# A change to a kernel

A Trainium2 kernel in raw Bass. Each change is traced through the code before it is run; then its result is given, and at the end why.

## The inputs

From the reference program:

~~~python
kernel_name = 'mk_perceiver_d1_seqx_r2_a6c956'
~~~

The reference program's inputs, by name, type and shape:

~~~text
x: float32 [8, 64, 512]
ctx_1024: float32 [8, 1601, 512]
L0_xattn_Wq: float32 [512, 512]
L0_xattn_bq: float32 [512]
L0_xattn_Wk: float32 [512, 512]
L0_xattn_bk: float32 [512]
L0_xattn_Wv: float32 [512, 512]
L0_xattn_bv: float32 [512]
L0_xattn_ln_gamma: float32 [512]
L0_xattn_ln_beta: float32 [512]
L0_attn_q_weight: float32 [512, 16, 32]
L0_attn_v_weight: float32 [512, 16, 32]
L0_attn_out_w: float32 [512, 512]
L0_attn_out_b: float32 [512]
L0_ffn_w_q: float32 [512, 512]
L0_ffn_w_k: float32 [512, 512]
L0_ffn_w_gate: float32 [512, 64]
L0_ffn_value_experts: float32 [8, 8, 512, 64]
L0_ffn_output_experts: float32 [8, 8, 64, 512]
~~~

## The kernel

This version passes the check below. Parts that the changes do not touch are left out, as marked.

~~~python
from contextlib import ExitStack
from math import sqrt
import concourse.bass as bass
from concourse import mybir
F32 = mybir.dt.float32
F32R = mybir.dt.float32r
BF16 = mybir.dt.bfloat16
ALU = mybir.AluOpType
ACT = mybir.ActivationFunctionType
AX_X = mybir.AxisListType.X
P = 128
MASKED = -1e30
LN_EPS = 1e-5
def perceiver_block(nc, a, out):
    B, S, D = a["x"].shape
    T = a["ctx_1024"].shape[1]
    N = B * S
    KC = D // P
    NT = N // P
# ... lines 20 to 24 left out
    D1 = D // H1
# ... lines 26 to 28 left out
    NG = S // 16
    INV1 = 1.0 / sqrt(D1)
# ... lines 31 to 33 left out
    assert (N, D, KC, NT, CH, NG) == (512, 512, 4, 4, 3, 4) and 0 < REM < P
    with ExitStack() as ctx:
# ... lines 36 to 43 left out
        xn = sb("xn", [P, NT, D])
        qT = sb("qT", [P, KC, N])
# ... lines 46 to 59 left out
        headmask = sb("headmask", [P, P])
        samepos = sb("samepos", [P, 8])
        apart = sb("apart", [P, 8], BF16)
        sqb = sb("sqb", [P, KC, NG, 4])
        rowrec = sb("rowrec", [P, KC, 4 * NG])
        causal = sb("causal", [P, 4 * P], BF16)
        neghalf = sb("neghalf", [P, S])
        cb = sb("cb", [P, KC, P])
# ... lines 68 to 94 left out
        vv = sxf[:, 0:NG * H1 * (D1 + 1)].rearrange("p (g h d) -> p g h d", g=NG, h=H1)
        vals = sxf[:, 0:NT * D].rearrange("p (i h e) -> p i h e", i=NT, h=H2)
        gmT = sxf[0:H2 * NE, 3136:3136 + N]
        oT = xn
        gate_rep = [wk, g32]
        o_buf = [mb, qT]
# ... lines 101 to 109 left out
        ps = ctx.enter_context(nc.psum_tensor("ps", [P, 8, 512], F32))
        acc, mir = ps[:, 0:3, :], ps[:, 3:6, :]
        bank = [ps[:, n, :] for n in range(8)]
        ld_x, ld_qv, ld_wq, ld_wv, ld_wk, ld_par = (sem(s) for s in ("ld_x", "ld_qv", "ld_wq", "ld_wv", "ld_wk", "ld_par"))
        ld_ctx = [sem(f"ld_ctx{c}") for c in range(CH + 1)]
        ld_first = sem("ld_first")
        first_hi, first_lo = sem("first_hi"), sem("first_lo")
        ld_bk, ld_bv, ld_wv2, ld_wg = (sem(s) for s in ("ld_bk", "ld_bv", "ld_wv2", "ld_wg"))
        ld_w = [sem("ld_w0"), sem("ld_w1")]
        consts, bfconst = sem("consts"), sem("bfconst")
        c_mm, c_done, ld_bq = sem("c_mm"), sem("c_done"), sem("ld_bq")
        s_stats, s_aggr, s_var, s_rstd, s_norm = (
            [sem(f"{s}{n}") for n in range(4)] for s in ("s_stats", "s_aggr", "s_var", "s_rstd", "s_norm"))
        xT_mm, xT_hi, xT_lo = sem("xT_mm"), sem("xT_hi"), sem("xT_lo")
        w_hi, w_lo = sem("w_hi"), sem("w_lo")
        q_mm, q_done = sem("q_mm"), sem("q_done")
        ctx_hi, ctx_lo, ctx_sum, sum_out = (sem(s) for s in ("ctx_hi", "ctx_lo", "ctx_sum", "sum_out"))
        gram_mm, cr_act, cr_dve, g_up, mir_mm, g_add, gt_mm, gh_done, gl_done = (
            sem(s) for s in ("gram_mm", "cr_act", "cr_dve", "g_up", "mir_mm", "g_add", "gt_mm", "gh_done", "gl_done"))
        m_mm, m_done, kv_mm, kv_done = (sem(s) for s in ("m_mm", "m_done", "kv_mm", "kv_done"))
        half_ones, s_mm, srow_done, sT_mm, s_done, r_mm, pick_done = (
            sem(s) for s in ("half_ones", "s_mm", "srow_done", "sT_mm", "s_done", "r_mm", "pick_done"))
        bk_near, rk_near, rv_sum, right_near, rb_done, r2_mm, r2_done = (
            sem(s) for s in ("bk_near", "rk_near", "rv_sum", "right_near", "rb_done", "r2_mm", "r2_done"))
        att_mm, y_done, xb_done, z_done, x1_done, ob_done = (
            sem(s) for s in ("att_mm", "y_done", "xb_done", "z_done", "x1_done", "ob_done"))
        qq_done, vv_mm, vv_done, samepos_done = (sem(s) for s in ("qq_done", "vv_mm", "vv_done", "samepos_done"))
        d_mm, d_add, d_exp, sqb_mm, sqb_done, d_rec, nv_mm, nv_done, vv_ones = (
            sem(s) for s in ("d_mm", "d_add", "d_exp", "sqb_mm", "sqb_done", "d_rec", "nv_mm", "nv_done", "vv_ones"))
        lg_mm, mx_done, nm_done, e_done, eT_mm, eT_done = (
            sem(s) for s in ("lg_mm", "mx_done", "nm_done", "e_done", "eT_mm", "eT_done"))
        pT_mm, pT_hi, pT_lo, op_mm, x2_done = (sem(s) for s in ("pT_mm", "pT_hi", "pT_lo", "op_mm", "x2_done"))
        k_done, wg_hi_done, wg_lo_done, gl_mm, gT_done, gl2_mm, ge_done, g_step, gm_done = (
            sem(s) for s in ("k_done", "wg_hi_done", "wg_lo_done", "gl_mm", "gT_done", "gl2_mm", "ge_done", "g_step", "gm_done"))
        gmT_mm, gmT_done, gm_stored = (sem(s) for s in ("gmT_mm", "gmT_done", "gm_stored"))
        ld_rep = [sem("ld_rep0"), sem("ld_rep1")]
        v_zero, v_mm, v_gated, v_added = (sem(s) for s in ("v_zero", "v_mm", "v_gated", "v_added"))
        e_rec, e_scaled, num_mm, oT_done = (sem(s) for s in ("e_rec", "e_scaled", "num_mm", "oT_done"))
        o_mul, o_hi, o_lo, out_mm, fin, st_out = (sem(s) for s in ("o_mul", "o_hi", "o_lo", "out_mm", "fin", "st_out"))
        block = ctx.enter_context(nc.Block())
        W_Q1, W_OUT, W_Q2, W_K2, W_VE, W_OE = 0, 1, 2, 3, 4, 4 + NE
        w_fixed = [a["qw"], a["owT"], a["wq2"], a["wk2"]]
        def blocks(w):
            return w.rearrange("(k p) n -> p k n", p=P)
        def half(h):
            return slice(4 * h, 4 * h + 4)
        def parts(e):
            return NT * (e + 1) if e < 2 else 2 * NT + e - 1
        def of_tile(i):
            return slice(i * P, (i + 1) * P)
        def num_tile(i):
            return bank[i][:, :].rearrange("p (k n) -> p k n", n=P)
        def chunk(c):
            return (slice(ROWS * c, ROWS * c + ROWS), P) if c < CH else (slice(CH * ROWS, CH * ROWS + 1), REM)
        def upper(t, bank_step):
            return t[:, 0:3 * bank_step].rearrange("p (m n) -> p m n", m=3)[:, :, 0:3 * P]
        def last_block(t):
            return t[:, 15 * P:16 * P]
        def lower(t):
            return t[:, P:16 * P].rearrange("p (m n) -> p m n", m=3)[:, :, 2 * P:4 * P]
        def xT_bank(n, k):
            return (6 + k % 2, (1, 2, 4, 5)[k], k)[n]
        def pair_base(n, h):
            return KC * (2 * n - 1) + KC * h
        def q2_bank(c):
            return bank[(7, 6, 4, 5)[c]]
# ... lines 176 to 182 stand in the diff
            return t[D1 * j:D1 * j + D1, D1 * c:D1 * c + D1]
        def by_head_of(t):
            return t.rearrange("p (c j d) -> p c j d", j=4, d=D1)
        def spread_heads(t):
            return t[:, 0:P].rearrange("p (c d) -> p c d", d=D1).unsqueeze(2).broadcast_to([P, KC, 4, D1])
        near_heads = headmask[:, :].rearrange("p (j d) -> p j d", d=D1).unsqueeze(1).broadcast_to([P, KC, 4, D1])
        def right_of(b):
            return raw[0:64, 4 + b, :] if b < B - 1 else psum_tmp[0:64, :]
        def rank2_bank(b):
            return bank[(1, 2, 0, 4, 1, 2, 4)[b]]
        def by_tile(t):
            return t.rearrange("p (c j d) -> p c j d", j=4, d=D1)
        def near4(rows):
            return hm4[rows, :].unsqueeze(1).unsqueeze(3).broadcast_to([rows.stop - rows.start, KC, 4, D1])
        def pair(n):
            return slice(2 * P * n, 2 * P * n + 2 * P)
        def near_heads_of(c):
            return kv[:, 2 * c:2 * c + 2, :].rearrange("p k n -> p (k n)")
        def near_bank(j):
            return (1, 2, 4, 5)[j]
        def num_bank(c, g):
            return ((0, 3), (6, 7), (1, 2), (4, 5))[c][g // 2]
        def num_heads(c):
            pairs = ps[:, 0:4:3, :] if c == 0 else ps[:, num_bank(c, 0):num_bank(c, 0) + 2, :]
            return pairs[:, :, 0:8 * (D1 + 1)].rearrange("p k (h d) -> p k h d", d=D1 + 1)
        def turn_bank(c):
            return bank[(0, 3, 1, 2)[c]]
        def natural(t):
            return t.rearrange("p (t s q) -> p s t q", t=B, q=8)
        def grouped(t):
            return t.rearrange("p (s t q) -> p s t q", t=B, q=8)
        def out_bank(i):
            return bank[(7, 6, 4, 5)[i]]
        def three(pe, dst, wh, wl, xh, xl, first, last):
            pe.matmul(dst, wh, xh, start=first, stop=False)
            pe.matmul(dst, wh, xl, start=False, stop=False)
            return pe.matmul(dst, wl, xh, start=False, stop=last)
        @block.sync
        def _(sp):
            def load_ctx(b, c):
                r, k = chunk(c)
                if c < CH:
                    src = a["ctx_1024"][b, c * P * ROWS:(c + 1) * P * ROWS, :].rearrange("(p r) d -> p r d", r=ROWS)
                else:
                    src = a["ctx_1024"][b, CH * P * ROWS:T, :].rearrange("p (r d) -> p r d", r=1)
                sp.dma_start(raw[0:k, r, :], src).then_inc(ld_ctx[c], 16)
            for t in (0, 2):
                sp.dma_start(raw[:, t:t + 2, :], a["ctx_1024"][0, 0:P * ROWS, :].rearrange("(p r) d -> p r d", r=ROWS)[:, t:t + 2, :]
                             ).then_inc(ld_ctx[0] if t else ld_first, 16)
            load_ctx(0, 1)
            sp.dma_start(xres[:, :, :], a["x"].rearrange("b s d -> (b s) d").rearrange("(i p) d -> p i d", p=P)).then_inc(ld_x, 16)
            load_ctx(0, 2)
            load_ctx(0, 3)
            sp.dma_start(mb[:, :, :], blocks(a["WqT"])).then_inc(ld_wq, 16)
            sp.dma_start(kv[:, 0:4, :], blocks(a["qw"])).then_inc(ld_qv, 16)
            sp.dma_start(kv[:, 4:8, :], blocks(a["vw"])).then_inc(ld_qv, 16)
            sp.dma_start(wv_raw, blocks(a["WvT"])).then_inc(ld_wv, 16)
            sp.dma_start(bq[:, :], a["bq"].rearrange("(k p) -> p k", p=P), allow_slow_non_contiguous=True).then_inc(ld_bq, 16)
            def next_ctx(b, c):
                sp.wait_ge(ctx_sum, b * NADD + (SUMMED[c] - NADD))
                load_ctx(b, c)
            next_ctx(1, 0)
            next_ctx(1, 1)
# ... lines 246 to 298 left out
        def _(pool):
            pool.memset(ident[:, :], 0.0).then_inc(consts, 1)
            pool.memset(identb[:, :], 0.0).then_inc(consts, 1)
            pool.memset(headmask[:, :], 1.0).then_inc(consts, 1)
# ... lines 303 to 316 left out
            hm = headmask[:, :].rearrange("p (h d) -> p h d", d=D1)
            pool.affine_select(out=hm, in_=hm, compare_op=ALU.is_ge, fill=0.0, base=0,
                               pattern=[[-D1, 4], [0, D1]], channel_multiplier=1).then_inc(consts, 1)
            pool.wait_ge(consts, 10 + NE)
            pool.affine_select(out=hm, in_=hm, compare_op=ALU.is_ge, fill=0.0, base=D1 - 1,
                               pattern=[[D1, 4], [0, D1]], channel_multiplier=-1).then_inc(consts, 1)
# ... lines 323 to 391 left out
        def _(act):
            def xT_high(n, ks=range(KC)):
                for k in ks:
                    act.wait_ge(xT_mm, KC * (n + n // 2) + k + 1)
                    act.activation(gh[:, k, :], bank[xT_bank(n, k)][:, :], ACT.Copy).then_inc(xT_hi, 1)
            def ctx_high(b, c, first):
# ... lines 398 to 401 left out
                act.activation(hi[0:k, r, :], raw[0:k, r, :], ACT.Copy).then_inc(ctx_hi, 1)
            def first_high(c, t):
# ... lines 404 to 408 left out
                act.activation(hi[:, r, :], raw[:, r, :], ACT.Copy).then_inc(first_hi if t < ROWS - 1 else ctx_hi, 1)
            def cross_rows(b):
# ... lines 411 to 413 left out
                for m in range(2):
                    act.activation(cross[:, m, :], bank[3 + m][:, :], ACT.Copy).then_inc(cr_act, 1)
                if isinstance(b, int) and b == B - 1:
                    act.wait_ge(s_mm, 1)
                    act.activation(srow, bank[7][:, :], ACT.Copy).then_inc(srow_done, 1)
# ... lines 419 to 422 left out
            def upper_copy():
                act.activation(upper(g32f, 5 * P), acc[:, :, 0:3 * P], ACT.Copy).then_inc(g_up, 1)
                act.activation(last_block(g32f), acc[:, 2, 3 * P:4 * P], ACT.Copy).then_inc(g_up, 1)
            def gh_high(b):
# ... lines 427 to 430 left out
                act.activation(lower(ghf), mir[:, 0:2, :].rearrange("p m n -> p (m n)")[:, 0:6 * P].rearrange("p (m n) -> p m n", m=3),
                               ACT.Copy).then_inc(gh_done, 1)
                act.activation(upper(ghf, 5 * P), upper(g32f, 5 * P), ACT.Copy).then_inc(gh_done, 1)
                act.activation(last_block(ghf), last_block(g32f), ACT.Copy).then_inc(gh_done, 1)
            def m_copy(b, ms=range(KC)):
                for m in ms:
                    act.wait_ge(m_mm, b * 4 + m + 1)
                    act.activation(mb[:, m, :], bank[6 + m % 2][:, :], ACT.Copy).then_inc(m_done, 1)
# ... lines 439 to 442 left out
            act.wait_ge(ld_wq, 16)
            act.activation(wvh[:, :, :], mb[:, :, :], ACT.Copy).then_inc(w_hi, 1)
            xT_high(0, (0, 1))
            act.wait_ge(gram_mm, 4)
            for m in range(2):
                act.activation(cross[:, m, :], bank[3 + m][:, :], ACT.Copy).then_inc(cr_act, 1)
            xT_high(0, (2, 3))
            upper_copy()
            ctx_high(1, 0, False)
            act.wait_ge(gt_mm, 1)
            act.activation(lower(g32f), mir[:, 0:2, :].rearrange("p m n -> p (m n)")[:, 0:6 * P].rearrange("p (m n) -> p m n", m=3),
                           ACT.Copy).then_inc(gh_done, 1)
            ctx_high(1, 1, False)
            ctx_high(1, 2, False)
            act.wait_ge(ld_wv, 16)
            act.wait_ge(q_mm, KC)
            act.activation(wvh[:, :, :], wv_raw, ACT.Copy).then_inc(w_hi, 1)
            act.wait_ge(gh_done, 1)
            act.wait_ge(g_add, 5)
            act.activation(gh[:, :, :], g32[:, :, :], ACT.Copy).then_inc(gh_done, 2)
            ctx_high(1, 3, False)
            cross_rows(1)
            ctx_high(2, 0, False)
            m_copy(0)
            gh_high(1)
            with act.Fori(2, B - 1) as b:
                for c in range(1, 4):
                    ctx_high(b, c, False)
                cross_rows(b)
                ctx_high(b + 1, 0, False)
                m_copy(b - 1)
                gh_high(b)
            for c in range(1, 4):
                ctx_high(B - 1, c, False)
            cross_rows(B - 1)
            def w_high(n, slot, count):
                act.wait_ge(ld_w[slot], 16 * count)
                act.activation(hi[:, half(slot), :], raw[:, half(slot), :], ACT.Copy).then_inc(w_hi, 1)
            m_copy(B - 2, (0,))
            act.wait_ge(sT_mm, 1)
            act.activation(scol[:, :, :].rearrange("p k (b r) -> p k b r", r=4),
                           bank[7][:, :].rearrange("p (k b r) -> p k b r", k=KC, b=B)[:, :, :, 0:4], ACT.Copy).then_inc(s_done, 1)
            m_copy(B - 2, (1,))
            w_high(W_Q1, 0, 1)
            m_copy(B - 2, (2,))
            def right_part(b):
                act.wait_ge(right_near, 1)
                act.activation(right_of(b), right, ACT.Copy, scale=batch_of[:, b:b + 1]).then_inc(rb_done, 1)
            for b in range(4):
                right_part(b)
            m_copy(B - 2, (3,))
            gh_high(B - 1)
            for b in range(4, B):
                right_part(b)
            m_copy(B - 1)
            def xT_pair_high(n, h):
                for k in range(KC):
                    act.wait_ge(xT_mm, pair_base(n, h) + k + 1)
                    act.activation(gh[:, k, pair(h)], bank[xT_bank(n, k)][:, pair(h)], ACT.Copy).then_inc(xT_hi, 1)
            xT_pair_high(1, 0)
            xT_pair_high(1, 1)
            w_high(W_OUT, 1, 1)
            for k in range(KC):
# ... lines 506 to 514 stand in the diff
            def values_out(g):
                act.wait_ge(vv_mm, g + 1)
                act.activation(vv[:, g, :, 0:D1], vv_bank(g)[:, :].rearrange("p (h d) -> p h d", d=D1), ACT.Copy,
                               scale=INV1).then_inc(vv_done, 1)
# ... lines 519 to 525 stand in the diff
            nearness(2)
            nearness(3)
            near_high(0)
            near_high(1)
            w_high(W_Q2, 0, 2)
            near_high(2)
            near_high(3)
            def exps(u):
                act.wait_ge(nm_done, u + 1)
                if u >= 2:
                    act.wait_ge(eT_mm, u - 1)
                for s in range(4):
                    act.activation(ering[:, u % 2, s * P:(s + 1) * P], bank[u % 2][:, s * P:(s + 1) * P], ACT.Exp,
                                   bias=negmax[:, u % 2, s:s + 1], scale=1.0, accum_out=esum[:, u % 2, s:s + 1]).then_inc(e_done, 1)
            act.wait_ge(ld_wg, 16)
            act.wait_ge(wg_hi_done, 1)
            act.activation(wg_hi, wg_raw, ACT.Copy).then_inc(wg_hi_done, 1)
            xT_pair_high(2, 0)
            act.wait_ge(op_mm, NT)
            w_high(W_K2, 1, 2)
            xT_pair_high(2, 1)
            for k in range(KC):
                act.wait_ge(q_mm, 2 * KC + k + 1)
                act.activation(qT[:, k, :], q2_bank(k)[:, :], ACT.Copy, scale=SCALE2).then_inc(q_done, 1)
            w_high(W_VE, 0, 3)
            act.wait_ge(gl_mm, 1)
            act.activation(gateT[0:H2 * NE, :], bank[0][0:H2 * NE, :], ACT.Copy).then_inc(gT_done, 1)
            act.wait_ge(gl2_mm, 1)
            act.activation(gates, bank[1][:, 0:NT * H2 * NE], ACT.Exp, scale=-1.0).then_inc(ge_done, 1)
            act.wait_ge(q_mm, 4 * KC)
            w_high(W_VE + 1, 1, 3)
            def expert_high(w, used):
                act.wait_ge(ld_w[w % 2], 16 * (3 + w // 2))
                act.wait_ge(used[0], used[1])
                act.activation(hi[:, half(w % 2), :], raw[:, half(w % 2), :], ACT.Copy).then_inc(w_hi, 1)
            for e in range(NE):
                if e:
                    expert_high(e + 1, (v_mm, e * NT))
                if e < 4:
                    exps(2 * e)
                    exps(2 * e + 1)
                if e == 0:
                    act.wait_ge(gmT_mm, 1)
                    act.activation(gmT, bank[2][0:H2 * NE, :], ACT.Copy).then_inc(gmT_done, 1)
            def o_high(e, i):
                act.wait_ge(o_mul, NT * e + i + 1)
                act.activation((wvh, gh)[e][:, :, of_tile(i)], o_buf[e][:, :, of_tile(i)], ACT.Copy).then_inc(o_hi, 1)
            o_high(0, 0)
            o_high(0, 1)
            o_high(0, 2)
            expert_high(NE + 1, (v_mm, NE * NT))
            o_high(0, 3)
            for i in range(NT):
                o_high(1, i)
            for e in range(2, NE):
                expert_high(NE + e, (out_mm, e - 1))
                act.wait_ge(o_mul, parts(e))
                act.activation((wvh, gh)[e % 2][:, :, :], o_buf[e % 2][:, :, :], ACT.Copy).then_inc(o_hi, 1)
        @block.tensor
        def _(pe):
            def value_query_products():
                pe.wait_ge(ld_qv, 32)
                pe.wait_ge(g_up, 2)
                for c in range(KC):
                    for k in range(KC):
                        for j in range(4):
                            cols = slice(c * P + D1 * j, c * P + D1 * j + D1)
                            mm = pe.matmul(head_block(bank[0], c, j), kv[:, k, cols], kv[:, 4 + k, cols], start=(k == 0), stop=(k == KC - 1))
                mm.then_inc(c_mm, 1)
            def transposes_2(h):
                if h:
                    pe.wait_ge(xT_lo, pair_base(2, h))
                for i in (2 * h, 2 * h + 1):
                    pe.wait_ge(s_norm[3], i + 1)
                    for k in range(KC):
                        mm = pe.transpose(bank[xT_bank(2, k)][:, i * P:(i + 1) * P], xn[:, i, k * P:(k + 1) * P], ident[:, :])
                        if i % 2:
                            mm.then_inc(xT_mm, 1)
            def first_transposes(part):
# ... lines 605 to 608 left out
                for k in (2 * part, 2 * part + 1):
                    for i in range(NT):
                        pe.wait_ge(s_norm[0], i + 1)
                        mm = pe.transpose(bank[xT_bank(0, k)][:, i * P:(i + 1) * P], xn[:, i, k * P:(k + 1) * P], ident[:, :])
                    mm.then_inc(xT_mm, 1)
            def first_queries(cs):
                for c in cs:
                    if c == 0:
                        pe.wait_ge(w_lo, 1)
                    if c >= 2:
                        pe.wait_ge(q_done, c - 1)
# ... lines 620 to 679 left out
            def g_transposes(b):
                pe.wait_ge(g_add, b * 5 + 5)
                for n, (row, col) in enumerate(((3, 0), (0, 1), (0, 2), (1, 2), (1, 3), (2, 3))):
                    mm = pe.transpose(mir[:, n // 4, (n % 4) * P:(n % 4 + 1) * P], g32[:, row, col * P:(col + 1) * P], ident[:, :])
                mm.then_inc(gt_mm, 1)
            def m_part(b, m, first):
                if first and m == 0:
                    pe.wait_ge(w_lo, 2)
                    pe.wait_ge(q_done, KC)
# ... lines 689 to 700 left out
            def kv_part(b):
# ... lines 702 to 705 left out
                for c in range(KC):
                    for k in range(KC):
                        for j in range(4):
                            cols = slice(c * P + D1 * j, c * P + D1 * j + D1)
                            mm = pe.matmul(head_block(bank[6], c, j), wk[:, k, cols], mb[:, k, cols],
                                           start=(k == 0 and not (last and c)), stop=(k == KC - 1 and not last), skip_group_check=last)
                if last:
                    for c in range(KC):
                        for j in range(4):
                            cols = slice(c * P + D1 * j, c * P + D1 * j + D1)
# ... lines 716 to 752 left out
                for k in range(KC):
                    mm = pe.transpose(bank[7][:, k * P:(k + 1) * P], srow[:, k * P:(k + 1) * P], ident[:, :])
                mm.then_inc(sT_mm, 1)
            def sum_rows():
                pe.wait_ge(g_up, 2 * B)
                pe.wait_ge(s_done, 1)
                pe.wait_ge(ld_wv2, 16)
                for k in range(KC):
                    pe.matmul(bank[0][32:64, :], scol[:, k, :], wk[:, k, :], start=(k == 0), stop=(k == KC - 1))
                    mm = pe.matmul(bank[0][0:32, :], scol[:, k, :], wv_again[:, k, :], start=(k == 0), stop=(k == KC - 1))
                mm.then_inc(r_mm, 1)
            def rank2(b):
                if b == 0:
                    pe.wait_ge(bk_near, 1)
                    pe.wait_ge(rk_near, 1)
                pe.wait_ge(rb_done, b + 1)
                if b == 2:
                    pe.wait_ge(right_near, 1)
                if b == 3:
                    pe.wait_ge(gl_done, 3 * B - 2)
                if b >= 4:
                    pe.wait_ge(r2_done, (1, 2, 4)[b - 4])
                for c in range(KC):
                    cols = slice(c * P, (c + 1) * P)
                    mm = pe.matmul(rank2_bank(b)[:, cols], left[:, cols], right_of(b)[:, cols], start=True, stop=True)
                mm.then_inc(r2_mm, 1)
            def attend(i):
                if i == 0:
                    pe.wait_ge(mir_mm, B)
                    pe.wait_ge(g_add, 5 * B)
                if i == 1:
                    pe.wait_ge(rk_near, 1)
                    pe.wait_ge(right_near, 1)
                pe.wait_ge(r2_done, min(2 * i + 2, B - 1))
                if i == NT - 1:
                    pe.wait_ge(kv_done, B)
                for c in range(KC):
                    for b in (2 * i, 2 * i + 1):
                        cols = slice(c * P, (c + 1) * P)
                        p0 = S * (b % 2)
                        mm = pe.matmul(att_bank(i)[p0:p0 + S, cols], qT[:, c, b * S:(b + 1) * S], kv[:, b, cols],
                                       start=True, stop=True)
                mm.then_inc(att_mm, 1)
            row_sums()
            m_part(B - 2, 0, False)
            turn_sums()
            mirror(B - 1)
            pe.wait_ge(s_done, 1)
            m_part(B - 2, 1, False)
            sum_rows()
            m_part(B - 2, 2, False)
            m_part(B - 2, 3, False)
            g_transposes(B - 1)
            kv_part(B - 2)
            for b in range(4):
                rank2(b)
            attend(0)
            attend(1)
            for b in range(4, B - 1):
                rank2(b)
            attend(2)
            def transposes_1(i):
                pe.wait_ge(s_norm[2], i + 1)
                for k in range(KC):
# ... lines 817 to 824 stand in the diff
                        if c == 0:
                            pe.wait_ge(xT_lo, KC + KC * n + k + 1)
                        cols = slice(c * P, (c + 1) * P)
                        mm = three(pe, q1_bank(c)[:, pair(n)], hi[:, k, cols], lo[:, k, cols], gh[:, k, pair(n)], gl[:, k, pair(n)],
                                   k == 0, k == KC - 1)
                    if n:
                        mm.then_inc(q_mm, 1)
            for m in range(KC):
                m_part(B - 1, m, False)
            pe.wait_ge(r2_done, B - 1)
            transposes_1(0)
            transposes_1(1)
            kv_part(B - 1)
            pe.wait_ge(xT_lo, 2 * KC)
# ... lines 839 to 847 stand in the diff
                else:
                    pe.wait_ge(d_add, 4)
                for j in range(4):
                    pe.matmul(bank[near_bank(j)][:, :], identb[:, :], apart[:, :].unsqueeze(1).broadcast_to([P, S, 8]),
                              start=True, stop=False, skip_group_check=True)
                pe.wait_ge(qq_done, 2 * p + 2)
                for cg in range(2):
                    for j in range(4):
                        row = slice(D1 * j, D1 * j + D1)
                        other = xn[row, 2 * p:2 * p + 2, :].rearrange("p c (g s n) -> p (c g) s n", s=2, n=S)[:, :, cg, :]
                        pe.matmul(ps[S * cg:S * cg + S, near_bank(j), :], neghalf[row, :], other, start=False, stop=False,
                                  skip_group_check=True)
                pe.wait_ge(q_done, KC + 2 * p + 2)
                for c in range(2):
                    for g in range(NG):
                        for cg in range(2):
                            tok = slice(g * P + S * cg, g * P + S * cg + S)
                            for j in range(4):
                                row = slice(D1 * j, D1 * j + D1)
                                dst = ps[S * cg:S * cg + S, near_bank(j), c * 2 * P + g * S:c * 2 * P + g * S + S]
# ... lines 868 to 888 stand in the diff
                    pe.wait_ge(vv_ones, 1)
                    pe.wait_ge(vv_done, NG)
                if c == 2:
                    pe.wait_ge(d_add, 8)
                for g in range(NG):
                    for j in range(4):
                        for cg in range(2):
                            row = slice(S * cg, S * cg + S)
                            col = (g % 2) * 4 + j
                            mm = pe.matmul(bank[num_bank(c, g)][row, col * (D1 + 1):(col + 1) * (D1 + 1)],
                                           near_heads_of(c)[row, j * 2 * P + g * S:j * 2 * P + g * S + S],
                                           vv[row, g, 4 * c + j, :], start=True, stop=True, skip_group_check=True)
                mm.then_inc(nv_mm, 1)
            def turn_values(c):
                pe.wait_ge(nv_done, c + 1)
                for g in range(NG):
                    tok = slice(g * P, (g + 1) * P)
# ... lines 906 to 913 stand in the diff
            turn_values(0)
            turn_values(1)
            def transpose_e(u):
                pe.wait_ge(e_scaled, u + 1)
                if u < 2:
                    pe.wait_ge(gmT_done, 1)
                else:
                    pe.wait_ge(eT_done, u - 1)
                for s in range(4):
                    mm = pe.transpose(bank[2 + u % 2][:, s * P:(s + 1) * P], ering[:, u % 2, s * P:(s + 1) * P], ident[:, :])
                mm.then_inc(eT_mm, 1)
            def out_part(i, ks):
                for k in ks:
                    pe.wait_ge(pT_lo, k + 1)
                    rows = slice(i * P, (i + 1) * P)
                    mm = three(pe, out_bank(i)[:, :], wvh[:, k, rows], wvl[:, k, rows], hi[:, 4 + k, :], lo[:, 4 + k, :],
                               k == 0, k == KC - 1)
                if k == KC - 1:
                    mm.then_inc(op_mm, 1)
            pe.wait_ge(w_lo, 4)
            near_values(2)
            out_part(0, (0, 1))
            near_values(3)
            out_part(1, (0, 1))
            turn_values(2)
            turn_values(3)
            out_part(2, (0, 1))
            for i in range(3):
                out_part(i, (2, 3))
            out_part(3, range(KC))
            def turn_gates():
                pe.wait_ge(gT_done, 1)
                ne = H2 * NE
                for i in range(NT):
                    mm = pe.transpose(bank[1][:, i * ne:(i + 1) * ne], gateT[0:ne, i * P:(i + 1) * P], ident[0:ne, 0:ne])
                mm.then_inc(gl2_mm, 1)
            def queries(c, h):
                if h == 0:
                    pe.wait_ge(x2_done, c + 1)
                for k in range(KC):
                    if c == 0:
                        pe.wait_ge(xT_lo, pair_base(2, h) + k + 1)
                    cols = slice(c * P, (c + 1) * P)
                    mm = three(pe, q2_bank(c)[:, pair(h)], hi[:, k, cols], lo[:, k, cols], gh[:, k, pair(h)], gl[:, k, pair(h)],
                               k == 0, k == KC - 1)
                if h:
                    mm.then_inc(q_mm, 1)
            def keys(c):
                for k in range(KC):
                    cols = slice(c * P, (c + 1) * P)
                    mm = three(pe, bank[(2, 3, 0, 1)[c]][:, :], hi[:, 4 + k, cols], lo[:, 4 + k, cols], gh[:, k, :], gl[:, k, :],
                               k == 0, k == KC - 1)
                mm.then_inc(q_mm, 1)
            pe.wait_ge(pT_lo, KC)
            transposes_2(0)
            pe.wait_ge(w_lo, 5)
            for c in range(3):
                queries(c, 0)
            transposes_2(1)
            queries(3, 0)
            for c in range(KC):
                queries(c, 1)
            pe.wait_ge(wg_lo_done, 1)
# ... lines 977 to 986 left out
            def logits_2(i):
                rows = slice(i * P, (i + 1) * P)
                if i == 0:
                    pe.wait_ge(k_done, KC)
                    pe.wait_ge(q_done, 2 * KC + 4)
# ... lines 992 to 996 left out
                for n in range(4):
                    for hh in range(2):
                        j = slice(D2 * hh, D2 * hh + D2)
                        mm = pe.matmul(bank[hh][:, n * P:(n + 1) * P], qT[j, n, rows], mb[j, n, rows], start=False, stop=(n == 3))
# ... lines 1001 to 1062 left out
        def _(dve):
            def norm_front(n, i):
                src = xn if n == 1 else xres
# ... lines 1066 to 1070 left out
            def norm_back(n, i):
                src = xn if n == 1 else xres
                dve.wait_ge(s_rstd[n], i + 1)
                dve.tensor_scalar(xn[:, i, :], src[:, i, :], mv[:, i, 0:1], rstd[:, i:i + 1],
# ... lines 1075 to 1079 left out
            def query_copy(k):
                dve.wait_ge(q_mm, k + 1)
                dve.tensor_scalar(qT[:, k, :], bank[6 + k % 2][:, :], bq[:, k:k + 1], INV1, ALU.add, ALU.mult).then_inc(q_done, 1)
# ... lines 1083 to 1156 left out
            dve.tensor_tensor(by_head_of(cb[:, :, :].rearrange("p k n -> p (k n)")), spread_heads(bank[0]), near_heads,
# ... lines 1158 to 1202 left out
            dve.tensor_tensor(by_tile(left[top, :]), by_tile(left[top, :]), near4(top), ALU.mult).then_inc(bk_near, 1)
            w_low(W_Q1, 0)
            dve.wait_ge(r_mm, 1)
            dve.wait_ge(ld_bv, 16)
            dve.scalar_tensor_tensor(out=right[top, :], in0=right[top, :], scalar=float(T), in1=bank[0][top, :],
                                     op0=ALU.mult, op1=ALU.add).then_inc(rv_sum, 1)
            dve.tensor_tensor(by_tile(left[low, :]), by_tile(bank[0][low, :]), near4(low), ALU.mult).then_inc(rk_near, 1)
            dve.wait_ge(rv_sum, 1)
            dve.wait_ge(pick_done, 3)
            dve.tensor_tensor(by_tile(right), by_tile(right), near4(slice(0, 64)), ALU.mult).then_inc(right_near, 1)
            gl_lower(B - 1)
            kv_copy(B - 2)
            def rank2_add(b):
                dve.wait_ge(r2_mm, b + 1)
                dve.wait_ge(kv_done, b + 1)
                dve.tensor_tensor(kv[:, b, :], kv[:, b, :], rank2_bank(b)[:, :], ALU.add).then_inc(r2_done, 1)
            def part1_out(i):
                dve.wait_ge(s_norm[0], i + 1)
                dve.wait_ge(att_mm, i + 1)
                dve.tensor_tensor(xn[:, i, :], xn[:, i, :], att_bank(i)[:, :], ALU.add).then_inc(y_done, 1)
                dve.wait_ge(y_done, i + 1)
                norm_front(1, i)
                dve.wait_ge(s_aggr[1], i + 1)
                if i == 0:
                    dve.wait_ge(ld_par, 48)
                dve.scalar_tensor_tensor(out=z[:, i, :], in0=xn[:, i, :], scalar=mv[:, i, 0:1], in1=gamma[:, :],
                                         op0=ALU.subtract, op1=ALU.mult).then_inc(z_done, 1)
            def part1_residual(i):
                dve.wait_ge(s_rstd[1], i + 1)
                dve.wait_ge(z_done, i + 1)
                dve.wait_ge(xb_done, i + 1)
                dve.scalar_tensor_tensor(out=xres[:, i, :], in0=z[:, i, :], scalar=rstd[:, i:i + 1], in1=xres[:, i, :],
                                         op0=ALU.mult, op1=ALU.add).then_inc(x1_done, 1)
                dve.wait_ge(x1_done, i + 1)
                norm_front(2, i)
            def xT_pair_low(n, h, ks):
                for k in ks:
                    dve.wait_ge(xT_hi, pair_base(n, h) + k + 1)
                    dve.tensor_tensor(gl[:, k, pair(h)], bank[xT_bank(n, k)][:, pair(h)], gh[:, k, pair(h)].bitcast(F32),
                                      ALU.subtract).then_inc(xT_lo, 1)
            for b in range(4):
                rank2_add(b)
            gl_upper(B - 1)
            part1_out(0)
            rank2_add(4)
            rank2_add(5)
            part1_out(1)
            rank2_add(6)
            part1_residual(0)
            part1_out(2)
            part1_residual(1)
            norm_back(2, 0)
            part1_residual(2)
            norm_back(2, 1)
            norm_back(2, 2)
            xT_pair_low(1, 0, range(KC))
            kv_copy(B - 1)
            part1_out(3)
            part1_residual(3)
            norm_back(2, 3)
            xT_pair_low(1, 1, range(KC))
            dve.memset(vv[:, :, :, D1:D1 + 1], 1.0).then_inc(vv_ones, 1)
            w_low(W_OUT, 1)
# ... lines 1266 to 1273 stand in the diff
                                      row, ALU.add).then_inc(d_add, 1)
            def values_out(g):
                dve.wait_ge(vv_mm, g + 1)
                dve.tensor_scalar(vv[:, g, :, 0:D1], vv_bank(g)[:, :].rearrange("p (h d) -> p h d", d=D1), INV1, None,
                                  ALU.mult).then_inc(vv_done, 1)
            def near_norm(c):
                dve.wait_ge(nv_mm, c + 1)
                dve.reciprocal(rowrec[:, c, :].rearrange("p (k h) -> p k h", k=2), num_heads(c)[:, :, :, D1]).then_inc(d_rec, 1)
                dve.wait_ge(d_rec, c + 1)
                per_head = rowrec[:, c, :].rearrange("p (k h) -> p k h", k=2).unsqueeze(3).broadcast_to([P, 2, 8, D1])
                dve.tensor_tensor(mb[:, c, :].rearrange("p (k h d) -> p k h d", k=2, d=D1), num_heads(c)[:, :, :, 0:D1], per_head,
                                  ALU.mult).then_inc(nv_done, 1)
            def near_low(c):
                dve.wait_ge(pT_hi, c + 1)
                dve.tensor_tensor(natural(wvl[:, c, :]), grouped(turn_bank(c)[:, :]), natural(wvh[:, c, :].bitcast(F32)),
                                  ALU.subtract).then_inc(pT_lo, 1)
            near_add(0)
            near_add(1)
            values_out(2)
            values_out(3)
            near_add(2)
            near_norm(0)
            near_add(3)
            near_norm(1)
            near_low(0)
            near_low(1)
            near_norm(2)
            near_norm(3)
            near_low(2)
            near_low(3)
            def unit_max(u):
                dve.wait_ge(lg_mm, u // 2 + 1)
                if u >= 2:
                    dve.wait_ge(e_done, 4 * (u - 1))
                blocks4 = bank[u % 2][:, :].rearrange("p (s n) -> p s n", n=P)
                dve.tensor_reduce(rz[:, u % 2, :], blocks4, AX_X, ALU.max).then_inc(mx_done, 1)
                dve.wait_ge(mx_done, u + 1)
                dve.tensor_scalar(negmax[:, u % 2, :], rz[:, u % 2, :], -1.0, None, ALU.mult).then_inc(nm_done, 1)
            def unit_scale(u):
                dve.wait_ge(e_done, 4 * (u + 1))
                dve.reciprocal(erec[:, u % 2, :], esum[:, u % 2, :]).then_inc(e_rec, 1)
                dve.wait_ge(e_rec, u + 1)
                e = ering[:, u % 2, :].rearrange("p (s n) -> p s n", n=P)
                dve.tensor_tensor(e, e, erec[:, u % 2, :].unsqueeze(2).broadcast_to([P, 4, P]), ALU.mult).then_inc(e_scaled, 1)
            def unit_eT(u, dst):
                dve.wait_ge(eT_mm, u + 1)
                dve.tensor_copy(dst, bank[2 + u % 2][:, :]).then_inc(eT_done, 1)
            w_low(W_Q2, 0)
            dve.wait_ge(wg_hi_done, 2)
            dve.tensor_tensor(wg_lo, wg_raw, wg_hi.bitcast(F32), ALU.subtract).then_inc(wg_lo_done, 1)
            def part2_out(i):
                dve.wait_ge(op_mm, i + 1)
                dve.wait_ge(ob_done, i + 1)
                dve.tensor_tensor(xres[:, i, :], xres[:, i, :], out_bank(i)[:, :], ALU.add).then_inc(x2_done, 1)
                dve.wait_ge(x2_done, i + 1)
            part2_out(0)
            norm_front(3, 0)
            part2_out(1)
            norm_front(3, 1)
            norm_back(3, 0)
            norm_back(3, 1)
            part2_out(2)
            xT_pair_low(2, 0, range(KC))
# ... lines 1337 to 1395 left out
            def o_times(e, i):
# ... lines 1397 to 1400 left out
                else:
                    dve.wait_ge(oT_done, i + 1)
                    dve.wait_ge(ld_rep[1], 32)
                    dve.tensor_tensor(qT[:, :, of_tile(i)], oT[:, :, of_tile(i)], gate_rep[1][:, :, of_tile(i)], ALU.mult).then_inc(o_mul, 1)
# ... lines 1405 to 1443 left out
def kernel(x, ctx_1024, L0_xattn_Wq, L0_xattn_bq, L0_xattn_Wk, L0_xattn_bk, L0_xattn_Wv, L0_xattn_bv,
# ... lines 1445 to 1449 left out
    D = x.shape[-1]
# ... lines 1451 to 1472 left out
~~~

## The check

Each version is built for the chip and then run in the instruction-level simulator with its race detector on. The run must end, and the outputs must be finite and agree with the reference within bounds. A version can fail by a data race, a semaphore race, a deadlock, NaN or inf, wrong values, a read of memory that it has not written, or a refusal by the build. The simulator fills memory that was never written with NaN and refuses most reads of bytes that still belong to an earlier tile.

## Change 1, to the kernel above

~~~diff
--- before.py
+++ after.py
@@ -176,7 +176,9 @@
         def q1_bank(c):
             return bank[(3, 0, 6, 7)[c]]
         def vv_bank(g):
-            return bank[(0, 6, 7, 3)[g]]
+            return bank[(6, 7, 3, 0)[g]]
+        def norm_bank(c):
+            return bank[(3, 0)[c // 2]]
         def att_bank(i):
             return bank[(5, 0, 3, 7)[i]]
         def head_block(t, c, j):
@@ -506,9 +508,10 @@
                 act.wait_ge(q_mm, KC + k + 1)
                 act.activation(grouped(qT[:, k, :]), natural(q1_bank(k)[:, :]), ACT.Copy).then_inc(q_done, 1)
                 act.activation(grouped(xn[:, k, :]), natural(q1_bank(k)[:, :]), ACT.Square).then_inc(qq_done, 1)
-            act.wait_ge(sqb_mm, 1)
-            act.activation(sqb[:, :, :, :].rearrange("p c g j -> p (c g j)"), bank[3][:, 0:KC * NG * 4], ACT.Copy,
-                           scale=-0.5).then_inc(sqb_done, 1)
+            def norms_out(m):
+                act.wait_ge(sqb_mm, m + 1)
+                act.activation(sqb[:, 2 * m:2 * m + 2, :, :].rearrange("p c g j -> p (c g j)"), norm_bank(2 * m)[:, 0:2 * NG * 4],
+                               ACT.Copy, scale=-0.5).then_inc(sqb_done, 1)
             def nearness(c):
                 act.wait_ge(d_add, 2 * c + 2)
                 act.activation(near_heads_of(c), near_heads_of(c), ACT.Exp, scale=2.0 * INV1).then_inc(d_exp, 1)
@@ -519,7 +522,9 @@
             def near_high(c):
                 act.wait_ge(pT_mm, c + 1)
                 act.activation(natural(wvh[:, c, :]), grouped(turn_bank(c)[:, :]), ACT.Copy).then_inc(pT_hi, 1)
+            norms_out(0)
             nearness(0)
+            norms_out(1)
             nearness(1)
             values_out(0)
             values_out(1)
@@ -817,8 +822,16 @@
                     mm = pe.transpose(bank[xT_bank(1, k)][:, i * P:(i + 1) * P], xn[:, i, k * P:(k + 1) * P], ident[:, :])
                     if i % 2:
                         mm.then_inc(xT_mm, 1)
-            def project_1(n):
-                for c in range(KC):
+            def half_norms(c):
+                pe.wait_ge(qq_done, c + 1)
+                for g in range(NG):
+                    col = (c % 2 * NG + g) * 4
+                    mm = pe.matmul(norm_bank(c)[:, col:col + 4], xn[:, c, g * P:(g + 1) * P],
+                                   headmask[:, :].rearrange("p (h d) -> p h d", d=D1)[:, :, 0], start=True, stop=True)
+                if c % 2:
+                    mm.then_inc(sqb_mm, 1)
+            def project_1(n, cs):
+                for c in cs:
                     if n == 0:
                         pe.wait_ge(y_done, (3, 2, 0, 4)[c])
                     for k in range(KC):
@@ -839,9 +852,12 @@
             transposes_1(2)
             attend(NT - 1)
             pe.wait_ge(w_lo, 3)
-            project_1(0)
+            project_1(0, range(KC))
             transposes_1(3)
-            project_1(1)
+            project_1(1, range(3))
+            half_norms(0)
+            project_1(1, range(3, KC))
+            half_norms(1)
             def distances(p):
                 if p == 0:
                     pe.wait_ge(samepos_done, 2)
@@ -868,21 +884,13 @@
                                 mm = pe.matmul(dst, qT[row, 2 * p + c, tok], qT[row, 2 * p + c, tok], start=False, stop=True,
                                                skip_group_check=True)
                 mm.then_inc(d_mm, 1)
-            def half_norms():
+            def head_values(g):
+                if g >= 2:
+                    pe.wait_ge(sqb_done, g - 1)
                 for c in range(KC):
-                    pe.wait_ge(qq_done, c + 1)
-                    for g in range(NG):
-                        mm = pe.matmul(bank[3][:, (c * NG + g) * 4:(c * NG + g) * 4 + 4], xn[:, c, g * P:(g + 1) * P],
-                                       headmask[:, :].rearrange("p (h d) -> p h d", d=D1)[:, :, 0], start=True, stop=True)
-                mm.then_inc(sqb_mm, 1)
-            def head_values():
-                for g in range(NG):
-                    if g == NG - 1:
-                        pe.wait_ge(sqb_done, 1)
-                    for c in range(KC):
-                        pe.wait_ge(q_done, KC + c + 1)
-                        mm = pe.matmul(vv_bank(g)[:, c * P:(c + 1) * P], qT[:, c, g * P:(g + 1) * P], cb[:, c, :], start=True, stop=True)
-                    mm.then_inc(vv_mm, 1)
+                    pe.wait_ge(q_done, KC + c + 1)
+                    mm = pe.matmul(vv_bank(g)[:, c * P:(c + 1) * P], qT[:, c, g * P:(g + 1) * P], cb[:, c, :], start=True, stop=True)
+                mm.then_inc(vv_mm, 1)
             def near_values(c):
                 pe.wait_ge(d_exp, c + 1)
                 if c == 0:
@@ -906,8 +914,12 @@
                     mm = pe.transpose(turn_bank(c)[:, tok], mb[:, c, tok], ident[:, :])
                 mm.then_inc(pT_mm, 1)
             distances(0)
-            half_norms()
-            head_values()
+            head_values(0)
+            half_norms(2)
+            head_values(1)
+            half_norms(3)
+            head_values(2)
+            head_values(3)
             distances(1)
             near_values(0)
             near_values(1)
@@ -1266,8 +1278,8 @@
             def near_add(c):
                 dve.wait_ge(d_mm, c // 2 + 1)
                 for m in range(2):
-                    if c == 0 and m == 0:
-                        dve.wait_ge(sqb_done, 1)
+                    if c % 2 == 0 and m == 0:
+                        dve.wait_ge(sqb_done, c // 2 + 1)
                     row = sqb[:, c, :, 2 * m:2 * m + 2].rearrange("p g j -> p j g").unsqueeze(3).broadcast_to([P, 2, NG, S])
                     dve.tensor_tensor(near_heads_of(c)[:, 4 * P * m:4 * P * m + 4 * P].rearrange("p (j g n) -> p j g n", j=2, n=S),
                                       ps[:, near_bank(2 * m):near_bank(2 * m) + 2, pair(c % 2)].rearrange("p j (g n) -> p j g n", n=S),
~~~

### Trace

1. Hunks in order.
 - `vv_bank` changes from banks (0, 6, 7, 3) to (6, 7, 3, 0), and `norm_bank(c)` is new: bank 3 for c = 0, 1 and bank 0 for c = 2, 3.
 - ACT: the single `sqb` copy becomes `norms_out(m)`, 32 columns each, waiting on `sqb_mm` m + 1 and incrementing `sqb_done`.
 - ACT order: `norms_out(0)`, `nearness(0)`, `norms_out(1)`, `nearness(1)`, then `values_out(0)` and `values_out(1)`.
 - PE: `half_norms(c)` handles one c, with `sqb_mm` at c = 1 and 3; `project_1` takes a list `cs`.
 - PE order: `project_1(1)` for c = 0..2, `half_norms(0)`, c = 3, `half_norms(1)`.
 - PE: `head_values(g)` handles one g, with a `sqb_done` wait for g >= 2.
 - PE order after `distances(0)`: values 0, norms 2, values 1, norms 3, values 2, values 3.
 - DVE: `near_add` waits `sqb_done` 1 at c = 0 and 2 at c = 2.

2. Shapes and columns. `col = (c % 2 * NG + g) * 4` with NG = 4 gives 0..12 for c even and 16..28 for c odd, so each pair fills columns 0..31. `norm_bank(2 * m)[:, 0:2 * NG * 4]` reads exactly 32. The output `sqb[:, 2 * m:2 * m + 2, :, :]` is 2·4·4 = 32 elements in order (c, g, j), matching the write order. `norm_bank(0)` and `norm_bank(2)` are banks 3 and 0, as written. ACT may read PSUM, and the fp32 output goes to SBUF. Every `half_norms` matmul is a complete group with `start=True`, so clearing bits for the whole bank costs no partial sum.

3. Does `half_norms(0)` overwrite bank 3 too early? `q1_bank` is (3, 0, 6, 7), so bank 3 holds the queries of c = 0. ACT reads it twice for k = 0: `act.activation(grouped(qT[:, k, :]), natural(q1_bank(k)[:, :]), ACT.Copy)` then the Square that increments `qq_done`. `pe.wait_ge(qq_done, c + 1)` with c = 0 waits for the Square, and the Trainium skill's PSUM page makes ACT's queue strict FIFO, so the Copy came before it. The q0 accumulation is closed too, since `q_mm` 5 preceded both reads. `half_norms(1)` waits `qq_done` 2 and uses bank 3 again. Closed.

4. Can the early wait in `half_norms(0)` deadlock? ACT needs `q_mm` KC + 1 = 5, which PE raised at the end of c = 0 in `project_1(1, range(3))`. Nothing in that k = 0 trip needs c = 3. For `half_norms(1)`, `q_mm` 6 is also already given. Closed.

5. `half_norms(2)` writes bank 0, whose queries are c = 1. It waits `qq_done` 3, which implies the k = 1 reads. `half_norms(3)` waits `qq_done` 4 and uses other columns of bank 0. Closed.

6. `head_values(0)` now writes bank 6, which is `q1_bank(2)`. What orders this write after ACT's reads of bank 6? The readers are the k = 2 Copy (`q_done` KC + 3 = 7) and the k = 2 Square (`qq_done` 3). PE waits ahead of the first write:
 - `half_norms(1)` waits `qq_done` 2;
 - `distances(0)` waits `pe.wait_ge(qq_done, 2 * p + 2)` = 2 and `pe.wait_ge(q_done, KC + 2 * p + 2)` = 6, plus `samepos_done` 2;
 - `head_values(0)`, g = 0, skips the `sqb_done` wait; at c = 0 it waits `q_done` 5 and at c = 1 `q_done` 6.
 So the c = 0 matmul into `vv_bank(0)[:, 0:128]` = bank 6 follows only the k = 1 Copy and Square. ACT's k = 2 pair waits only on `q_mm` 7, raised before `half_norms(0)`. Neither side orders the two accesses. In the earlier version `half_norms()` ran through `qq_done` 4 before any `head_values`, so the removed order carried this guard.

7. Could another wait supply the order? The `sqb_done` 1 wait would imply ACT past all four k trips, but it is used only at g >= 2. `samepos_done` is raised in lines left out; its name and the 8-column `samepos` tile suggest constants, and no printed line ties it to `qq_done` 3. The c = 2 matmul of `head_values(0)` waits `q_done` 7, covering the Copy of k = 2 but not its Square, and it comes after the writes of c = 0 and 1 in any case. The distance matmuls between give time, but time is not an order. The suspicion stands: PE writes bank 6 on all quadrants while ACT may be reading it, a data race and a bank collision under the PSUM page's rule.

8. `head_values(1)` into bank 7, the queries of c = 3. Before it, `half_norms(2)` gives `qq_done` 3 and `head_values(0)`'s last trip gave `q_done` 8, the Copy of k = 3. The Square of k = 3 raises `qq_done` 4, which PE first waits for in `half_norms(3)`, afterwards. A second unordered pair, Square read against PE write in bank 7.

9. `head_values(2)`, bank 3: g - 1 = 1 waits `sqb_done` 1, after `norms_out(0)` read bank 3. `head_values(3)`, bank 0: `sqb_done` 2 follows `norms_out(1)`'s read. Both ordered.

10. Cycle check. `norms_out(1)` sits behind `nearness(0)`, which needs `d_add` 2. DVE's `near_add(0)` needs `d_mm` 1 and `sqb_done` 1, both available after `distances(0)` and `norms_out(0)`. PE reaches `half_norms(3)` without waiting on `norms_out(1)`, so `sqb_done` 2 arrives, and then `vv_mm` 3 and 4 for DVE. No cycle. `near_add(2)` reads `sqb[:, 2]` behind `sqb_done` 2, and `near_add(3)` follows it on DVE, so nothing unwritten is read.

11. Later users of the moved banks: `near_values(0)` uses banks 0 and 3 after `vv_done` NG = 4, which covers ACT's and DVE's reads of all four value banks; `near_values(1)` uses 6 and 7 after the same wait. Closed.

12. Weighing: the missing order at bank 6 exists on every schedule as a gap in the waits, and bank 7 repeats it one step later. Wrong queries could follow if ACT were late, but the detector meets the unordered access first. The forecast is a data race on PSUM bank 6 between `head_values(0)` on PE and ACT's k = 2 reads of the query projection.

Verdict before the run: it fails with a data race (chance of passing: 5 in 100).

### Result

The version failed with a data race.

~~~text
PsumBankConflict: PSUM bank conflict (core 0): PE WRITE(ps) and the earlier Activation READ(ps) both use PSUM bank 6, partitions 0-31, and nothing orders them: the earlier instruction is Activation instruction #160 and engine PE is only synchronized with Activation instructions through #158.
Prior Instruction I-687 : ACT Activation out=[dt.float32@xn_set+1024:[[2048, 128], [1, 512]]] in=[dt.float32@ps_set+3072:[[4096, 128], [8, 8], [64, 8], [1, 8]], 0, 1, 0] func=ActivationFunctionType.Square  update:S[qq_done]++1
Current Instruction I-2535 :  PE Matmult wait:S[q_done]>=5 out=[dt.float32@ps_set+3072:[[4096, 128], [1, 128]]] in=[dt.float32@cb_set:[[512, 128], [1, 128]], dt.float32@qT_set:[[2048, 128], [1, 128]]] start_tensor_calc=True stop_tensor_calc=True tile_size=(128, 128) tile_position=(0, 0) 
~~~

## Trying a fix

Step 6: PE's `head_values(0)` write to bank 6 waits `q_done` 5, while Activation #160, the k = 2 Square of `qq_done`, is unordered; PE is synchronized only through #158. Step 8 repeats it for bank 7. Each first write needs its own Square: `qq_done` 3, then 4.

~~~diff
--- before.py
+++ after.py
@@ -888,4 +888,6 @@
                 if g >= 2:
                     pe.wait_ge(sqb_done, g - 1)
+                else:
+                    pe.wait_ge(qq_done, g + 3)
                 for c in range(KC):
                     pe.wait_ge(q_done, KC + c + 1)
~~~

`qq_done` 3 puts the bank 6 write after the k = 2 Copy and Square, and 4 does the same for bank 7 with k = 3. ACT raises both counts from `q_mm` 7 and 8, which PE has already issued, so no cycle arises. Banks 3 and 0 keep their `sqb_done` waits, and the split halves stay in place. The remaining risk is an order resting on left-out lines; the printed waits make that small. Chance of passing: 93 in 100.

The patched version passed the check.

The run confirms that the patched version meets no reported race, deadlock or wrong value; it was not run on a chip. The patch cures the fault: `qq_done` 3 orders bank 6 and `qq_done` 4 orders bank 7, though no run tested the bank 7 wait alone. It gives up only the unsafe overlap with the Copy and Square of k = 2 and with the Square of k = 3, and keeps the split norms, the new bank order and the `sqb_done` waits.

## Why change 1 failed

Before the change, `half_norms()` waited `qq_done` through 4 ahead of all of `head_values()`. Those waits guarded the norms' own reads of `xn` and also the later writes to the query banks; the split moved the last two of them behind writes that needed them.

The rule is in the Trainium skill's PSUM page: a TensorE write and a ScalarE access to one bank and quadrant must not overlap. If they did overlap on a chip, that page reports an error status and wrong read data, so the harm is real; not run.

The trace in hindsight. The forecast was right. Step 6 decided it: "the c = 0 matmul into `vv_bank(0)[:, 0:128]` = bank 6 follows only the k = 1 Copy and Square".

Step 8's second pair, in bank 7, is not reported by the message, which names the first conflict only. The code supports it, and the patched version orders it with its own wait at g = 1.

Step 7 left `samepos_done` open because its increments lie in lines left out; the message settles that doubt for bank 6, since nothing had synchronized PE with the k = 2 Square.

Steps 6 and 8 are the deciding ones, and both hold.

To carry over. When a block of PE work is split and PSUM banks are reassigned, recheck that each first write to a bank is ordered after the last accesses to that bank by ScalarE and VectorE, since a wait in the old block may have guarded later writes as well.
